# A change to a kernel

A Trainium2 kernel in raw Bass. Each change is traced through the code before it is run; then its result is given, and at the end why.

## The inputs

From the reference program:

~~~python
kernel_name = 'mk_sandwich_d1_jaxref_r8_04eed4'
_drawn_inputs = setup_inputs
def setup_inputs(seed: int=0):
    np.random.seed(seed)
    _w = jnp.asarray
    def _L0_attn_setup():
        import jax, jax.numpy as jnp
        import numpy as np
        D_MODEL = 128
        NUM_HEADS = 16
        D_K = D_MODEL // NUM_HEADS
        B, S = (4, 256)
        key = jax.random.key(seed)
        k1, k2, k3 = jax.random.split(key, 3)
        x = jax.random.normal(k1, (B, S, D_MODEL), dtype=jnp.float32)
        w_qkv = jax.random.normal(k2, (3, NUM_HEADS, D_K, D_MODEL), dtype=jnp.float32) / np.sqrt(D_MODEL)
        w_o = jax.random.normal(k3, (D_MODEL, D_MODEL), dtype=jnp.float32) / np.sqrt(D_MODEL)
        return {'x': x, 'w_qkv': w_qkv, 'w_o': w_o}
    _L0_attn_in = _L0_attn_setup()
    def _L0_ffn_setup():
        import jax, jax.numpy as jnp
        import numpy as np
        D_MODEL = 128
        DEPTH = 8
        M = 2 ** DEPTH
        N_INTERNAL = M - 1
        B, T = (8, 512)
        def _leaf_probs(gate):
            BT = gate.shape[0]
            lp = jnp.ones((BT, M), dtype=gate.dtype)
            for level in range(DEPTH):
                n = 2 ** level
                half = M // (2 * n)
                g = gate[:, n - 1:2 * n - 1]
                f = jnp.stack([1.0 - g, g], axis=-1)
                f = jnp.broadcast_to(f[..., None], (BT, n, 2, half))
                lp = lp * f.reshape(BT, M)
            return lp
        key = jax.random.key(seed)
        ks = jax.random.split(key, 7)
        x = jax.random.normal(ks[0], (B, T, D_MODEL), dtype=jnp.float32)
        Wq = jax.random.normal(ks[1], (D_MODEL, D_MODEL), dtype=jnp.float32) * 0.02
        routers = jax.random.normal(ks[2], (N_INTERNAL, D_MODEL), dtype=jnp.float32) * 0.02
        leaf_keys = jax.random.normal(ks[3], (M, D_MODEL), dtype=jnp.float32) * 0.02
        leaf_values = jax.random.normal(ks[4], (M, D_MODEL), dtype=jnp.float32) * 0.02
        Wout_w = jax.random.normal(ks[5], (D_MODEL, D_MODEL), dtype=jnp.float32) * 0.02
        Wout_b = jax.random.normal(ks[6], (D_MODEL,), dtype=jnp.float32) * 0.02
        return {'x': x, 'Wq': Wq, 'routers': routers, 'leaf_keys': leaf_keys, 'leaf_values': leaf_values, 'Wout_w': Wout_w, 'Wout_b': Wout_b}
    _L0_ffn_in = _L0_ffn_setup()
    _d = {'L0_attn_x': _L0_attn_in['x'], 'L0_attn_w_qkv': _L0_attn_in['w_qkv'], 'L0_attn_w_o': _L0_attn_in['w_o'], 'L0_ffn_Wq': _L0_ffn_in['Wq'], 'L0_ffn_routers': _L0_ffn_in['routers'], 'L0_ffn_leaf_keys': _L0_ffn_in['leaf_keys'], 'L0_ffn_leaf_values': _L0_ffn_in['leaf_values'], 'L0_ffn_Wout_w': _L0_ffn_in['Wout_w'], 'L0_ffn_Wout_b': _L0_ffn_in['Wout_b']}
    _x0 = _d['L0_attn_x']
    _d['L0_attn_x'] = jax.random.normal(jax.random.fold_in(jax.random.key(seed), 1), (32, 256, 128), dtype=_x0.dtype)
    del _x0
    return _d
def setup_inputs(seed=0):
    import zlib
    import numpy as np
    out = dict(_drawn_inputs(seed))
    spreads = {}
    factors = {'L0_ffn_Wq': 8.0,
     'L0_ffn_routers': 8.0,
     'L0_ffn_leaf_values': 7.314,
     'L0_ffn_Wout_w': 7.051}
    for name, (base, spread) in spreads.items():
        noise = np.random.default_rng([zlib.crc32(name.encode()), seed]).standard_normal(out[name].shape)
        drawn = base * np.exp(spread * noise) if base else spread * noise
        out[name] = jnp.asarray(drawn.astype(out[name].dtype))
    for name, factor in factors.items():
        out[name] = (out[name] * factor).astype(out[name].dtype)
    return out
~~~

## The kernel

This version passes the check below. Parts that the changes do not touch are left out, as marked.

~~~python
from contextlib import ExitStack
import numpy as np
import concourse.bass as bass
from concourse import mybir
ALU = mybir.AluOpType
ACT = mybir.ActivationFunctionType
AX_X = mybir.AxisListType.X
F32 = mybir.dt.float32
BF16 = mybir.dt.bfloat16
BATCHES, SEQ, D = 32, 256, 128
HEADS, DK = 16, 8
TILE = 128
PAIRS = HEADS // 2
LEVELS = 8
NODES = 2**LEVELS - 1
GATES = NODES + 1
HALF = 2 ** (LEVELS - 1)
# ... lines 18 to 20 left out
STACK = len(PARTS) * 2 * DK
MROWS = 3
BANK = 512
UNITS = 12
# ... lines 25 to 31 stand in the diff
T_MAX = 27
J_M, T_MROWS = 40, 41
T_EXP = 46
T_CAUSAL0, T_CAUSAL1 = 47, 48
T_PV = 51
# ... lines 37 to 43 stand in the diff
J_LPT, J_RET = 85, 95
T_LN4_STATS, T_LN4_NORM, T_OUT, T_STORE = 96, 98, 99, 100
MISC_JOBS = (J_XT, J_QK, J_V, J_M, J_O[0], J_O[1], J_OT, J_Y, J_X1T, J_Z, J_LPT, J_RET)
LAST = T_STORE // SLOTS
# ... lines 48 to 51 left out
class Batch:
    def __init__(self, turn, at):
# ... lines 54 to 57 left out
        self.two, self.four = at % 2, at % 4
    def has(self, back):
        return self.least >= back
    def count(self, per, plus):
        return self.turn * (TURN * per) + (self.at * per + plus)
    def turns_of(self, ring, per, back=0):
        return self.turn * (TURN // ring * per) + ((self.at - back) // ring + 1) * per
# ... lines 65 to 68 left out
    def batch(self, slot, time):
        if (time - slot) % SLOTS:
            return None
        b = Batch(self.turn, self.at - (time - slot) // SLOTS)
        return b if b.live else None
# ... lines 74 to 81 left out
def sandwich_kernel(nc, x, w_qkv, w_o, Wq, routers, leaf_keys, leaf_values, Wout_w, Wout_b, out):
    x_v = x.rearrange("b (t p) d -> b p t d", p=TILE)
    out_v = out.rearrange("b (t p) d -> b p t d", p=TILE)
    with ExitStack() as ctx:
        def sb(name, shape, dt=F32):
            return ctx.enter_context(nc.sbuf_tensor(name, shape, dt))
        def sem(name):
            return ctx.enter_context(nc.semaphore(name))
        misc = [ctx.enter_context(nc.psum_tensor(f"misc{i}", [128, BANK], F32)) for i in range(2)]
        smax = [ctx.enter_context(nc.psum_tensor(f"smax{i}", [128, BANK], F32)) for i in range(2)]
        sexp = [ctx.enter_context(nc.psum_tensor(f"sexp{i}", [128, BANK], F32)) for i in range(2)]
# ... lines 93 to 98 left out
        eps = sb("eps", [128, 2])
        zero2 = sb("zero2", [128, 2])
        wraw = sb("wraw", [128, 9, 128])
        wT = sb("wT", [128, 9, 128])
        rraw = sb("rraw", [127, 128])
        rT = sb("rT", [128, GATES])
        wqk = sb("wqk", [128, 2, 128])
# ... lines 106 to 112 stand in the diff
        biasb = sb("biasb", [128, 128], BF16)
        xin = [sb(f"xin{i}", [128, 2, 128]) for i in range(2)]
        xn = [sb(f"xn{i}", [128, 2, 128]) for i in range(2)]
        xT = [sb(f"xT{i}", [128, 256]) for i in range(2)]
        parts = [sb(f"parts{i}", [128, 6, 256], BF16) for i in range(2)]
        rest = [sb(f"rest{i}", [128, 2, 256]) for i in range(2)]
        qsec = [sb(f"qsec{i}", [128, 3, 2, 256], BF16) for i in range(2)]
# ... lines 120 to 122 left out
        mx = [sb(f"mx{i}", [128, HEADS, 2]) for i in range(2)]
        mrest = [sb(f"mrest{i}", [32, 128]) for i in range(2)]
        mparts = [sb(f"mparts{i}", [32, 3, 128], BF16) for i in range(2)]
        probs = [sb(f"probs{i}", [128, UNITS, BANK]) for i in range(2)]
        oraw = [sb(f"oraw{i}", [128, 2, BANK]) for i in range(2)]
        rden = [sb(f"rden{i}", [128, 2, HEADS]) for i in range(2)]
        onorm = [sb(f"onorm{i}", [128, 2, HEADS, DK]) for i in range(2)]
        oT = [sb(f"oT{i}", [128, 256]) for i in range(2)]
        y = [sb(f"y{i}", [128, 2, 128]) for i in range(2)]
        yn = [sb(f"yn{i}", [128, 2, 128]) for i in range(2)]
        xres = [sb(f"xres{i}", [128, 2, 128]) for i in range(2)]
        x1 = [sb(f"x1{i}", [128, 2, 128]) for i in range(4)]
        x1n = [sb(f"x1n{i}", [128, 2, 128]) for i in range(2)]
        x1T = [sb(f"x1T{i}", [128, 256]) for i in range(2)]
        u = [sb(f"u{i}", [128, 2, GATES]) for i in range(2)]
        tree = [sb(f"tree{i}", [128, 2, 256]) for i in range(2)]
        right = [sb(f"right{i}", [128, 2, HALF]) for i in range(2)]
        lpT = [sb(f"lpT{i}", [128, 2, 2, 128]) for i in range(2)]
        ret = [sb(f"ret{i}", [128, 2, 128]) for i in range(2)]
        retn = [sb(f"retn{i}", [128, 2, 128]) for i in range(2)]
        outb = [sb(f"outb{i}", [128, 2, 128]) for i in range(2)]
        stats = [[sb(f"stats{k}_{i}", [128, 2, 6]) for i in range(2)] for k in range(4)]
# ... lines 145 to 150 stand in the diff
        bias_loaded = sem("bias_loaded")
        bias_placed = sem("bias_placed")
        zeroed = sem("zeroed")
        const_ready = sem("const_ready")
        vset = sem("vset")
        w_turned = sem("w_turned")
# ... lines 157 to 162 stand in the diff
        x_loaded = [sem(f"x_loaded{i}") for i in range(2)]
        xres_loaded = [sem(f"xres_loaded{i}") for i in range(2)]
        stacked = [sem(f"stacked{i}") for i in range(4)]
        mrows_in = [sem(f"mrows_in{i}") for i in range(2)]
        stored = [sem(f"stored{i}") for i in range(2)]
        stats_done = [sem(f"stats_done{k}") for k in range(4)]
        mv_ready = [sem(f"mv_ready{k}") for k in range(4)]
        rstd_step = [sem(f"rstd_step{k}") for k in range(4)]
        xn_ready = sem("xn_ready")
        xT_ps = sem("xT_ps")
# ... lines 173 to 178 left out
        lo_ready = sem("lo_ready")
        qsec_ready = sem("qsec_ready")
        v_ready = sem("v_ready")
        smax_ps = sem("smax_ps")
        max_done = sem("max_done")
        m_ps = sem("m_ps")
        m_step = sem("m_step")
# ... lines 186 to 191 left out
        rden_ready = sem("rden_ready")
        onorm_ready = sem("onorm_ready")
        oT_ps = sem("oT_ps")
        oT_ready = sem("oT_ready")
        y_ps = sem("y_ps")
        y_ready = sem("y_ready")
        yn_ready = sem("yn_ready")
        x1_ready = sem("x1_ready")
        x1n_ready = sem("x1n_ready")
        x1T_ps = sem("x1T_ps")
        x1T_ready = sem("x1T_ready")
        z_ps = sem("z_ps")
        u_ready = sem("u_ready")
        tree_step = sem("tree_step")
        lpT_ps = sem("lpT_ps")
        lpT_ready = sem("lpT_ready")
        ret_ps = sem("ret_ps")
        ret_ready = sem("ret_ready")
        retn_ready = sem("retn_ready")
        out_ready = sem("out_ready")
        TREE = 2 * (LEVELS - 1) + 1
        w_src = [w_qkv[i].rearrange("h k m -> (h k) m") for i in range(3)] + [
            w_o, Wout_w, Wq, routers[0:128, :], leaf_values[0:128, :], leaf_values[128:256, :]]
        W_Q, W_K, W_V, W_O, W_OUT, W_FQ, W_R0, W_L0, W_L1 = range(9)
        block = ctx.enter_context(nc.Block())
        @block.sync
        def _(sp):
# ... lines 219 to 224 left out
            for st in steps(sp):
                for slot in range(SLOTS):
# ... lines 227 to 232 left out
                    if b:
                        if b.has(4):
                            sp.wait_ge(sexp_ps, b.count(UNITS, -3 * UNITS))
                        for j, (_, part) in enumerate(PARTS):
# ... lines 237 to 242 left out
                            sp.dma_start(kd[b.four][16 * j:16 * j + 16, :, :],
                                         parts[b.two][:, 5 - part, :]).then_inc(stacked[b.four], 16)
                        sp.wait_ge(qsec_ready, b.count(2, 2))
                        for j, (part, _) in enumerate(PARTS):
                            sp.dma_start(qs[b.four][16 * j:16 * j + 16, :, :, :].rearrange("p h s t -> p h (s t)"),
                                         qsec[b.two][:, part, :, :].rearrange("p s t -> p (s t)")
                                         ).then_inc(stacked[b.four], 16)
                    b = st.batch(slot, T_MROWS)
                    if b:
                        sp.wait_ge(m_step, b.count(4, 4))
                        for j in range(MROWS):
                            sp.dma_start(qs[b.four][STACK + j:STACK + j + 1, :, :, :].rearrange("p h s t -> p (h s t)"),
                                         mparts[b.two][:, j, :]).then_inc(mrows_in[b.two], 16)
                    b = st.batch(slot, T_RELOAD)
                    if b:
                        if b.has(2):
# ... lines 259 to 267 left out
        def _(pool):
# ... lines 269 to 273 left out
            nc.gpsimd.memset(eps[:, :], EPS).then_inc(zeroed, 1)
# ... lines 275 to 277 left out
                                    base=0, pattern=[[-1, 128]], channel_multiplier=1).then_inc(const_ready, 1)
            nc.gpsimd.affine_select(out=identb[:, :], in_=identb[:, :], compare_op=ALU.not_equal, fill=1.0,
                                    base=0, pattern=[[-1, 128]], channel_multiplier=1).then_inc(const_ready, 1)
            nc.gpsimd.affine_select(out=mask[:, :], in_=mask[:, :], compare_op=ALU.is_ge, fill=MASKED,
# ... lines 282 to 296 stand in the diff
                    pool.wait_ge(step, b.count(4, 3))
                    nc.gpsimd.tensor_tensor(nmr[k][two][:, :], zero2[:, :], mr[k][two][:, :],
                                            ALU.subtract).then_inc(step, 1)
# ... lines 300 to 303 left out
                                        pattern=[[0, 4], [1, 128]], channel_multiplier=-1
                                        ).then_inc(causal_done, 1)
            for st in steps(pool):
# ... lines 307 to 313 stand in the diff
                        nc.gpsimd.tensor_tensor(parts[b.two][:, 2:4, :], rest[b.two][:, :, :],
                                                parts[b.two][:, 1:5:3, :], ALU.subtract).then_inc(lo_ready, 1)
                    for g in range(4):
# ... lines 317 to 320 left out
                        b = st.batch(slot, T_CAUSAL1 + 3 * g)
                        if b:
                            causal(b, 3 * g + 3, probs[b.two][:, 3 * g + 2, :].rearrange(
# ... lines 324 to 330 stand in the diff
                        pool.wait_ge(xres_loaded[b.two], b.turns_of(2, 16))
                        nc.gpsimd.tensor_tensor(x1[b.four][:, :, :], xres[b.two][:, :, :], yn[b.two][:, :, :],
# ... lines 333 to 342 stand in the diff
                        if b.has(2):
                            pool.wait_ge(stored[b.two], b.turns_of(2, 16, 2))
                        nc.gpsimd.tensor_tensor(outb[b.two][:, :, :], x1[b.four][:, :, :], retn[b.two][:, :, :],
                                                ALU.add).then_inc(out_ready, 1)
        @block.scalar
        def _(act):
            def copy(dst, src):
                return nc.scalar.activation(dst, src, ACT.Copy)
            act.wait_ge(w_turned, 1)
            copy(wT[:, W_V, :], misc[0][:, 256:384]).then_inc(w_copied, 1)
            for j in (W_Q, W_K):
                copy(wqk[:, j, :].rearrange("p (a d h) -> p a d h", a=2, d=DK),
                     misc[0][:, 128 * j:128 * j + 128].rearrange("p (h a d) -> p a d h", a=2, d=DK)
                     ).then_inc(w_copied, 1)
            copy(wT[:, W_O, :], misc[0][:, 384:512]).then_inc(w_copied, 1)
            act.wait_ge(w_turned, 2)
            copy(rT[:, 0:128], misc[1][:, 0:128]).then_inc(w_copied, 1)
            copy(wT[:, W_L0:W_L1 + 1, :].rearrange("p a n -> p (a n)"), misc[1][:, 128:384]).then_inc(w_copied, 1)
            copy(wT[:, W_OUT, :], misc[1][:, 384:512]).then_inc(w_copied, 1)
            act.wait_ge(w_turned, 3)
# ... lines 363 to 375 stand in the diff
                        if b.has(2):
                            act.wait_ge(v_ps, b.count(1, -1))
                        copy(xT[b.two][:, :], misc[slot % 2][:, 0:256]).then_inc(xT_ready, 1)
                    b = st.batch(slot, J_QK)
                    if b:
                        act.wait_ge(qk_ps, b.count(1, 1))
                        if b.has(2):
                            act.wait_ge(stacked[(b.four + 2) % 4], b.turns_of(4, 16 * 12, 2))
                        copy(parts[b.two][:, 0::5, :], misc[slot % 2][:, :].rearrange("p (a n) -> p a n", a=2)
                             ).then_inc(hi_ready, 1)
                    b = st.batch(slot, T_QK_LOW)
                    if b:
                        act.wait_ge(rest_ready, b.count(1, 1))
                        copy(parts[b.two][:, 1:5:3, :], rest[b.two][:, :, :]).then_inc(mid_ready, 1)
                    b = st.batch(slot, J_V)
                    if b:
                        act.wait_ge(v_ps, b.count(1, 1))
                        if b.has(4):
# ... lines 394 to 396 left out
                        copy(vaug[b.four][:, :, :, 0:DK],
                             misc[slot % 2][:, 0:256].rearrange("p (t h d) -> p t h d", t=2, d=DK)
                             ).then_inc(v_ready, 1)
                    for g in (1, 3):
                        b = st.batch(slot, T_PV + 3 * g)
                        if b:
                            act.wait_ge(pv_ps, b.count(4, g + 1))
                            if b.has(2):
# ... lines 405 to 407 left out
                    if b:
                        act.wait_ge(oT_ps, b.count(1, 1))
                        if b.has(2):
                            act.wait_ge(y_ps, b.count(1, -1))
                        copy(oT[b.two][:, :], misc[slot % 2][:, 0:256]).then_inc(oT_ready, 1)
# ... lines 413 to 426 stand in the diff
                        if b.has(2):
                            act.wait_ge(z_ps, b.count(1, -1))
                        copy(x1T[b.two][:, :], misc[slot % 2][:, 0:256]).then_inc(x1T_ready, 1)
                    b = st.batch(slot, J_Z)
                    if b:
                        act.wait_ge(z_ps, b.count(1, 1))
                        if b.has(2):
                            act.wait_ge(tree_step, b.count(TREE, -TREE))
                        nc.scalar.activation(u[b.two][:, :, :].rearrange("p t n -> p (t n)"), misc[slot % 2][:, :],
                                             ACT.Tanh, scale=0.5).then_inc(u_ready, 1)
                    b = st.batch(slot, J_LPT)
                    if b:
                        act.wait_ge(lpT_ps, b.count(1, 1))
                        if b.has(2):
                            act.wait_ge(ret_ps, b.count(1, -1))
                        copy(lpT[b.two][:, :, :, :].rearrange("p t a n -> p (t a n)"), misc[slot % 2][:, :]
                             ).then_inc(lpT_ready, 1)
# ... lines 444 to 457 stand in the diff
                            act.wait_ge(sexp_ps, b.count(UNITS, n + 1))
                            if b.has(2):
                                act.wait_ge(pv_ps, b.count(4, -8 + n // 3 + 1))
                            nc.scalar.activation(probs[b.two][:, n, :], sexp[n % 2][:, :], ACT.Exp,
                                                 scale=float(DK) ** -0.5).then_inc(exp_done, 1)
        @block.vector
        def _(dve):
# ... lines 465 to 467 left out
            for i in range(2):
                nc.vector.memset(qsec[i][:, :, :, :], 0.0).then_inc(vset, 1)
            nc.vector.memset(biasb[:, :], 0.0).then_inc(vset, 1)
            nc.vector.memset(wg[:, NODES:GATES], 0.0).then_inc(vset, 1)
            dve.wait_ge(vset, 12)
# ... lines 473 to 516 stand in the diff
                        if b.has(2):
                            dve.wait_ge(lo_ready, b.count(1, -1))
# ... lines 519 to 600 stand in the diff
                            g, kind = n // 3, n % 3
# ... lines 602 to 616 stand in the diff
                return nc.tensor.matmul(dst, lhsT, rhs, start=start, stop=stop, skip_group_check=True)
            pe.wait_ge(const_ready, 6)
            pe.wait_ge(w_loaded, 160)
            for j in range(4):
                last = nc.tensor.transpose(misc[0][:, 128 * j:128 * j + 128], wraw[:, j, :], ident[:, :])
            last.then_inc(w_turned, 1)
            for j, w in enumerate((W_R0, W_L0, W_L1, W_OUT)):
                last = nc.tensor.transpose(misc[1][:, 128 * j:128 * j + 128], wraw[:, w, :], ident[:, :])
            last.then_inc(w_turned, 1)
            nc.tensor.transpose(smax[0][:, 0:127], rraw[:, :], ident[0:127, 0:127]).then_inc(w_turned, 1)
            pe.wait_ge(w_copied, 8)
            mm(smax[1][:, 0:NODES], wraw[:, W_FQ, :], rT[:, 0:NODES], True, True).then_inc(w_fused, 1)
            leaves = wT[:, W_L0:W_L1 + 1, :].rearrange("p a n -> p (a n)")
            mm(sexp[0][:, 0:128], leaves[:, 0::2], wT[:, W_OUT, :], True, True)
            mm(sexp[0][:, 128:256], leaves[:, 1::2], wT[:, W_OUT, :], True, True).then_inc(w_fused, 1)
# ... lines 632 to 634 left out
            def causal_mask(dst, heads):
                mm(dst, identb[:, :], mask[:, :].unsqueeze(1).broadcast_to([128, heads, 128]), True, False)
            misc_read = {J_XT: (xT_ready, 1, 1), J_QK: (rest_ready, 1, 1), J_V: (v_ready, 1, 1), J_M: (m_step, 4, 2),
                         J_O[0]: (onorm_ready, 2, 1), J_O[1]: (onorm_ready, 2, 2), J_OT: (oT_ready, 1, 1),
                         J_Y: (y_ready, 1, 1), J_X1T: (x1T_ready, 1, 1), J_Z: (u_ready, 1, 1),
                         J_LPT: (lpT_ready, 1, 1), J_RET: (ret_ready, 1, 1)}
            for st in steps(pe):
                for slot in range(SLOTS):
                    bank = misc[slot % 2]
# ... lines 644 to 652 left out
                    if b:
                        pe.wait_ge(xn_ready, b.count(2, 2))
                        for t in range(2):
                            last = nc.tensor.transpose(bank[:, 128 * t:128 * t + 128], xn[b.two][:, t, :], ident[:, :])
                        last.then_inc(xT_ps, 1)
                    b = st.batch(slot, J_QK)
                    if b:
                        pe.wait_ge(xT_ready, b.count(1, 1))
                        for j in range(2):
                            last = mm(bank[:, 256 * j:256 * j + 256], wqk[:, j, :], xT[b.two][:, :], True, True)
                        last.then_inc(qk_ps, 1)
                    b = st.batch(slot, J_V)
                    if b:
                        for t in range(2):
                            last = mm(bank[:, 128 * t:128 * t + 128], xT[b.two][:, 128 * t:128 * t + 128],
                                      wT[:, W_V, :], True, True)
                        last.then_inc(v_ps, 1)
                    b = st.batch(slot, J_M)
                    if b:
                        pe.wait_ge(max_done, b.count(UNITS, UNITS))
                        nc.tensor.transpose(bank[0:32, 0:128], mx[b.two][:, :, :].rearrange("p h t -> p (h t)"),
                                            ident[:, :]).then_inc(m_ps, 1)
                    for x in range(2):
                        b = st.batch(slot, J_O[x])
                        if b:
                            pe.wait_ge(oraw_ready, b.count(2, x + 1))
                            for t in range(2):
                                for g in range(2):
                                    last = nc.tensor.transpose(bank[:, 256 * t + 128 * g:256 * t + 128 * g + 128],
                                                               oraw[b.two][:, x, 256 * g + 128 * t:256 * g + 128 * t + 128],
                                                               ident[:, :])
                            last.then_inc(o_ps, 1)
                    b = st.batch(slot, J_OT)
                    if b:
                        pe.wait_ge(onorm_ready, b.count(2, 2))
                        for t in range(2):
                            last = nc.tensor.transpose(bank[:, 128 * t:128 * t + 128],
                                                       onorm[b.two][:, t, :, :].rearrange("p h d -> p (h d)"), ident[:, :])
                        last.then_inc(oT_ps, 1)
                    b = st.batch(slot, J_Y)
                    if b:
# ... lines 694 to 700 stand in the diff
                        pe.wait_ge(x1n_ready, b.count(2, 2))
                        for t in range(2):
                            last = nc.tensor.transpose(bank[:, 128 * t:128 * t + 128], x1n[b.two][:, t, :], ident[:, :])
                        last.then_inc(x1T_ps, 1)
                    b = st.batch(slot, J_Z)
                    if b:
                        pe.wait_ge(x1T_ready, b.count(1, 1))
                        for t in range(2):
                            last = mm(bank[:, GATES * t:GATES * t + GATES], x1T[b.two][:, 128 * t:128 * t + 128],
                                      wg[:, :], True, True)
                        last.then_inc(z_ps, 1)
                    b = st.batch(slot, J_LPT)
                    if b:
                        pe.wait_ge(tree_step, b.count(TREE, TREE))
                        for t in range(2):
                            nc.tensor.transpose(bank[:, 256 * t:256 * t + 128], tree[b.two][:, t, HALF:2 * HALF], ident[:, :])
                            last = nc.tensor.transpose(bank[:, 256 * t + 128:256 * t + 256], right[b.two][:, t, :], ident[:, :])
                        last.then_inc(lpT_ps, 1)
                    b = st.batch(slot, J_RET)
                    if b:
                        pe.wait_ge(lpT_ready, b.count(1, 1))
                        mm(bank[:, 0:256], onesb[:, :], biasb[:, :].unsqueeze(1).broadcast_to([128, 2, 128]), True, False)
                        for t in range(2):
                            mm(bank[:, 128 * t:128 * t + 128], lpT[b.two][:, t, 0, :], lva[:, :], False, False)
                            last = mm(bank[:, 128 * t:128 * t + 128], lpT[b.two][:, t, 1, :], lvb[:, :], False, True)
                        last.then_inc(ret_ps, 1)
                    for n in range(UNITS):
                        b = st.batch(slot, T_EXP + n)
                        if b:
                            g, kind = n // 3, n % 3
                            if n == 0:
                                pe.wait_ge(mrows_in[b.two], b.turns_of(2, 48))
                            if n >= 2 or b.has(1):
                                pe.wait_ge(exp_done, b.count(UNITS, n - 1))
                            S, Q, K = sexp[n % 2], qs[b.four], kd[b.four]
                            if kind < 2:
                                hp = 2 * g + kind
                                last = mm(S[:, :], K[0:STACK + MROWS, hp, 0:128],
# ... lines 739 to 745 left out
                    for n in range(UNITS):
                        b = st.batch(slot, T_MAX + n)
                        if b:
# ... lines 749 to 753 left out
                            S, Q, K = smax[n % 2], qs[b.four], kd[b.four]
# ... lines 755 to 767 left out
                    for g in range(4):
                        b = st.batch(slot, T_PV + 3 * g)
                        if b:
# ... lines 771 to 776 left out
                            O = pvps[g // 2]
# ... lines 778 to 805 left out
~~~

## The check

Each version is built for the chip and then run in the instruction-level simulator with its race detector on. The run must end, and the outputs must be finite and agree with the reference within bounds. A version can fail by a data race, a semaphore race, a deadlock, NaN or inf, wrong values, a read of memory that it has not written, or a refusal by the build. The simulator fills memory that was never written with NaN and refuses most reads of bytes that still belong to an earlier tile.

## Change 1, to the kernel above

~~~diff
--- before.py
+++ after.py
@@ -25,7 +25,7 @@
 SLOTS = 12
 TURN = 4
 T_LOAD = 0
-T_LN1_STATS, T_LN1_NORM = 6, 8
+T_LN1_STATS, T_LN1_NORM = 7, 10
 J_XT = 12
 J_QK, T_QK_REST, T_QK_LOW, T_STACK = 14, 15, 16, 18
 J_V = 15
@@ -37,7 +37,7 @@
 T_RELOAD = 60
 J_O = (58, 65)
 J_OT, J_Y = 67, 69
-T_LN2_STATS, T_LN2_NORM, T_X1 = 70, 72, 73
+T_LN2_STATS, T_LN2_NORM, T_X1 = 70, 71, 72
 T_LN3_STATS, T_LN3_NORM = 74, 76
 J_X1T, J_Z = 78, 80
 T_TREE = 81
@@ -106,7 +106,11 @@
         wg = sb("wg", [128, GATES])
         lva = sb("lva", [128, 128])
         lvb = sb("lvb", [128, 128])
-        lvd = sb("lvd", [128, 128])
+        lvd = sb("lvd", [128, 3, 128])
+        woc = sb("woc", [128, 128])
+        cstats = sb("cstats", [128, 4, 6])
+        cmean = sb("cmean", [128, 4, 2])
+        bias_c = sb("bias_c", [1, 128])
         bias0 = sb("bias0", [1, 128])
         bias_r = sb("bias_r", [1, 2, 128])
         bias_p = sb("bias_p", [1, 3, 128], BF16)
@@ -145,6 +149,8 @@
         mv = [[sb(f"mv{k}_{i}", [128, 2, 2]) for i in range(2)] for k in range(4)]
         vare = [[sb(f"vare{k}_{i}", [128, 2]) for i in range(2)] for k in range(4)]
         rstd = [[sb(f"rstd{k}_{i}", [128, 2]) for i in range(2)] for k in range(4)]
+        msq = [[sb(f"msq{k}_{i}", [128, 2]) for i in range(2)] for k in range(4)]
+        square = sb("square", [128, 2, 128])
         mr = [[sb(f"mr{k}_{i}", [128, 2]) for i in range(2)] for k in range(4)]
         nmr = [[sb(f"nmr{k}_{i}", [128, 2]) for i in range(2)] for k in range(4)]
         w_loaded = sem("w_loaded")
@@ -157,6 +163,7 @@
         w_copied = sem("w_copied")
         w_fused = sem("w_fused")
         lv_step = sem("lv_step")
+        centre_step = sem("centre_step")
         w_ready = sem("w_ready")
         bias_step = sem("bias_step")
         buffers_set = sem("buffers_set")
@@ -282,15 +289,17 @@
                                     base=0, pattern=[[-1, 128]], channel_multiplier=1).then_inc(const_ready, 1)
             nc.gpsimd.affine_select(out=onesb[:, :], in_=onesb[:, :], compare_op=ALU.is_ge, fill=1.0,
                                     base=-3, pattern=[[0, 128]], channel_multiplier=1).then_inc(const_ready, 1)
-            def rstd_of(k, b, steps_each):
+            def rstd_of(k, b):
+                two, step = b.two, rstd_step[k]
+                steps_each = 4 if k == 0 else 2
                 pool.wait_ge(mv_ready[k], b.count(2, 2))
-                two, step = b.two, rstd_step[k]
-                nc.gpsimd.tensor_tensor(vare[k][two][:, :], mv[k][two][:, :, 1], eps[:, :],
+                variance = msq[k][two][:, :] if k in (1, 3) else mv[k][two][:, :, 1]
+                nc.gpsimd.tensor_tensor(vare[k][two][:, :], variance, eps[:, :],
                                         ALU.add).then_inc(step, 1)
                 pool.wait_ge(step, b.count(steps_each, 1))
                 nc.gpsimd.tensor_tensor(rstd[k][two][:, :], vare[k][two][:, :], neghalf[:, :],
                                         ALU.pow).then_inc(step, 1)
-                if steps_each == 4:
+                if k == 0:
                     pool.wait_ge(step, b.count(4, 2))
                     nc.gpsimd.tensor_tensor(mr[k][two][:, :], mv[k][two][:, :, 0], rstd[k][two][:, :],
                                             ALU.mult).then_inc(step, 1)
@@ -307,7 +316,7 @@
                 for slot in range(SLOTS):
                     b = st.batch(slot, T_LN1_STATS)
                     if b:
-                        rstd_of(0, b, 2)
+                        rstd_of(0, b)
                     b = st.batch(slot, T_QK_LOW)
                     if b:
                         pool.wait_ge(mid_ready, b.count(1, 1))
@@ -324,7 +333,7 @@
                                 "p (h s) -> p h s", h=4))
                     b = st.batch(slot, T_LN2_STATS)
                     if b:
-                        rstd_of(1, b, 4)
+                        rstd_of(1, b)
                     b = st.batch(slot, T_X1)
                     if b:
                         pool.wait_ge(yn_ready, b.count(2, 2))
@@ -333,10 +342,10 @@
                                                 ALU.add).then_inc(x1_ready, 1)
                     b = st.batch(slot, T_LN3_STATS)
                     if b:
-                        rstd_of(2, b, 2)
+                        rstd_of(2, b)
                     b = st.batch(slot, T_LN4_STATS)
                     if b:
-                        rstd_of(3, b, 4)
+                        rstd_of(3, b)
                     b = st.batch(slot, T_OUT)
                     if b:
                         pool.wait_ge(retn_ready, b.count(2, 2))
@@ -363,13 +372,26 @@
             copy(rT[:, 128:NODES], smax[0][:, 0:127]).then_inc(w_copied, 1)
             act.wait_ge(w_fused, 1)
             copy(wg[:, 0:NODES], smax[1][:, 0:NODES]).then_inc(w_ready, 1)
-            def normalise(k, b, dst, src):
+            def mean_squares(k, b, src):
                 for t in range(2):
-                    nc.scalar.activation(dst[b.two][:, t, :], src[b.two][:, t, :], ACT.Identity,
-                                         bias=nmr[k][b.two][:, t:t + 1], scale=rstd[k][b.two][:, t:t + 1]
-                                         ).then_inc(yn_ready if k == 1 else retn_ready, 1)
+                    nc.scalar.activation(square[:, t, :], src[:, 128 * t:128 * t + 128], ACT.Square,
+                                         scale=float(D) ** -0.5, accum_out=msq[k][b.two][:, t:t + 1]
+                                         ).then_inc(mv_ready[k], 1)
+            def scale_rows(k, b, dst, src, ready):
+                for t in range(2):
+                    nc.scalar.activation(dst[:, t, :], src[:, t, :], ACT.Copy, scale=rstd[k][b.two][:, t:t + 1]
+                                         ).then_inc(ready, 1)
             for st in steps(act):
                 for slot in range(SLOTS):
+                    b = st.batch(slot, T_LN1_NORM)
+                    if b:
+                        act.wait_ge(rstd_step[0], b.count(4, 4))
+                        if b.has(2):
+                            act.wait_ge(xT_ps, b.count(1, -1))
+                        for t in range(2):
+                            nc.scalar.activation(xn[b.two][:, t, :], xin[b.two][:, t, :], ACT.Identity,
+                                                 bias=nmr[0][b.two][:, t:t + 1], scale=rstd[0][b.two][:, t:t + 1]
+                                                 ).then_inc(xn_ready, 1)
                     b = st.batch(slot, J_XT)
                     if b:
                         act.wait_ge(xT_ps, b.count(1, 1))
@@ -413,14 +435,16 @@
                     b = st.batch(slot, J_Y)
                     if b:
                         act.wait_ge(y_ps, b.count(1, 1))
+                        mean_squares(1, b, misc[slot % 2])
                         copy(y[b.two][:, :, :].rearrange("p t n -> p (t n)"), misc[slot % 2][:, 0:256]
                              ).then_inc(y_ready, 1)
                     b = st.batch(slot, T_LN2_NORM)
                     if b:
-                        act.wait_ge(rstd_step[1], b.count(4, 4))
+                        act.wait_ge(rstd_step[1], b.count(2, 2))
                         if b.has(2):
                             act.wait_ge(x1_ready, b.count(1, -1))
-                        normalise(1, b, yn, y)
+                        act.wait_ge(y_ready, b.count(1, 1))
+                        scale_rows(1, b, yn[b.two], y[b.two], yn_ready)
                     b = st.batch(slot, J_X1T)
                     if b:
                         act.wait_ge(x1T_ps, b.count(1, 1))
@@ -444,14 +468,16 @@
                     b = st.batch(slot, J_RET)
                     if b:
                         act.wait_ge(ret_ps, b.count(1, 1))
+                        mean_squares(3, b, misc[slot % 2])
                         copy(ret[b.two][:, :, :].rearrange("p t n -> p (t n)"), misc[slot % 2][:, 0:256]
                              ).then_inc(ret_ready, 1)
                     b = st.batch(slot, T_LN4_NORM)
                     if b:
-                        act.wait_ge(rstd_step[3], b.count(4, 4))
+                        act.wait_ge(rstd_step[3], b.count(2, 2))
                         if b.has(2):
                             act.wait_ge(out_ready, b.count(1, -1))
-                        normalise(3, b, retn, ret)
+                        act.wait_ge(ret_ready, b.count(1, 1))
+                        scale_rows(3, b, retn[b.two], ret[b.two], retn_ready)
                     for n in range(UNITS):
                         b = st.batch(slot, T_EXP + n)
                         if b:
@@ -473,44 +499,68 @@
             for i in range(4):
                 last = nc.vector.memset(vaug[i][:, :, :, DK:DK + 1], 1.0)
             last.then_inc(buffers_set, 1)
+            centred = [0]
+            def centre(dst, src, rows):
+                n = centred[0]
+                centred[0] += 1
+                nc.vector.bn_stats(cstats[0:rows, n, :], src).then_inc(centre_step, 1)
+                dve.wait_ge(centre_step, 3 * n + 1)
+                nc.vector.bn_aggr(cmean[0:rows, n, :], cstats[0:rows, n, :]).then_inc(centre_step, 1)
+                dve.wait_ge(centre_step, 3 * n + 2)
+                nc.vector.tensor_scalar(dst, src, cmean[0:rows, n, 0:1], None, ALU.subtract).then_inc(centre_step, 1)
+                dve.wait_ge(centre_step, 3 * n + 3)
             dve.wait_ge(bias_loaded, 16)
+            centre(bias_c[:, :], bias0[:, :], 1)
             for j in range(3):
-                src = bias0[:, :] if j == 0 else bias_r[:, j - 1, :]
+                src = bias_c[:, :] if j == 0 else bias_r[:, j - 1, :]
                 nc.vector.tensor_copy(bias_p[:, j, :], src).then_inc(bias_step, 1)
                 if j < 2:
                     dve.wait_ge(bias_step, 2 * j + 1)
                     nc.vector.tensor_tensor(bias_r[:, j, :], src, bias_p[:, j, :], ALU.subtract).then_inc(bias_step, 1)
                     dve.wait_ge(bias_step, 2 * j + 2)
+            dve.wait_ge(w_copied, 4)
+            centre(woc[:, :], wT[:, W_O, :], 128)
             dve.wait_ge(w_fused, 2)
-            nc.vector.tensor_scalar(lva[:, :], sexp[0][:, 0:128], 0.5 ** (LEVELS - 1), None, ALU.mult).then_inc(lv_step, 1)
-            nc.vector.tensor_scalar(lvd[:, :], sexp[0][:, 128:256], 0.5 ** LEVELS, None, ALU.mult).then_inc(lv_step, 1)
+            nc.vector.tensor_scalar(lvd[:, 0, :], sexp[0][:, 0:128], 0.5 ** (LEVELS - 1), None, ALU.mult).then_inc(lv_step, 1)
+            nc.vector.tensor_scalar(lvd[:, 1, :], sexp[0][:, 128:256], 0.5 ** LEVELS, None, ALU.mult).then_inc(lv_step, 1)
             dve.wait_ge(lv_step, 2)
-            nc.vector.scalar_tensor_tensor(out=lvb[:, :], in0=lva[:, :], scalar=-0.5, in1=lvd[:, :],
+            centre(lva[:, :], lvd[:, 0, :], 128)
+            centre(lvd[:, 2, :], lvd[:, 1, :], 128)
+            nc.vector.scalar_tensor_tensor(out=lvb[:, :], in0=lva[:, :], scalar=-0.5, in1=lvd[:, 2, :],
                                            op0=ALU.mult, op1=ALU.add).then_inc(w_ready, 1)
             def stats_of(k, b, src):
-                two = b.two
                 for t in range(2):
-                    nc.vector.bn_stats(stats[k][two][:, t, :], src[:, t, :]).then_inc(stats_done[k], 1)
+                    nc.vector.bn_stats(stats[k][b.two][:, t, :], src[:, t, :]).then_inc(stats_done[k], 1)
+            def aggregate(k, b):
                 for t in range(2):
                     dve.wait_ge(stats_done[k], b.count(2, t + 1))
                     dve.nop(nofuse=True)
-                    nc.vector.bn_aggr(mv[k][two][:, t, :], stats[k][two][:, t, :]).then_inc(mv_ready[k], 1)
-            def normalise(k, b, dst, src, ready):
-                for t in range(2):
-                    nc.vector.tensor_scalar(dst[:, t, :], src[:, t, :], mv[k][b.two][:, t, 0:1],
-                                            rstd[k][b.two][:, t:t + 1], ALU.subtract, ALU.mult).then_inc(ready, 1)
+                    nc.vector.bn_aggr(mv[k][b.two][:, t, :], stats[k][b.two][:, t, :]).then_inc(mv_ready[k], 1)
+            def tree_level(b, k):
+                U, L, n = u[b.two], tree[b.two], 2**k
+                if k == 0:
+                    dve.wait_ge(u_ready, b.count(1, 1))
+                    if b.has(2):
+                        dve.wait_ge(lpT_ps, b.count(1, -1))
+                    nc.vector.tensor_scalar(L[:, :, 2:3], U[:, :, 0:1], -1.0, 1.0, ALU.mult, ALU.add
+                                            ).then_inc(tree_step, 1)
+                    nc.vector.tensor_scalar(L[:, :, 3:4], U[:, :, 0:1], 1.0, None, ALU.add).then_inc(tree_step, 1)
+                    return
+                dve.wait_ge(tree_step, b.count(TREE, 2 * k))
+                if k < LEVELS - 1:
+                    nc.vector.scalar_tensor_tensor(
+                        out=L[:, :, 2 * n:4 * n:2], in0=U[:, :, n - 1:2 * n - 1], scalar=1.0,
+                        in1=L[:, :, n:2 * n], op0=ALU.subtract, op1=ALU.mult, reverse0=True).then_inc(tree_step, 1)
+                dst = L[:, :, 2 * n + 1:4 * n:2] if k < LEVELS - 1 else right[b.two][:, :, :]
+                nc.vector.scalar_tensor_tensor(
+                    out=dst, in0=U[:, :, n - 1:2 * n - 1], scalar=1.0,
+                    in1=L[:, :, n:2 * n], op0=ALU.add, op1=ALU.mult).then_inc(tree_step, 1)
             for st in steps(dve):
                 for slot in range(SLOTS):
                     b = st.batch(slot, T_LN1_STATS)
                     if b:
                         dve.wait_ge(x_loaded[b.two], b.turns_of(2, 16))
                         stats_of(0, b, xin[b.two])
-                    b = st.batch(slot, T_LN1_NORM)
-                    if b:
-                        dve.wait_ge(rstd_step[0], b.count(2, 2))
-                        if b.has(2):
-                            dve.wait_ge(xT_ps, b.count(1, -1))
-                        normalise(0, b, xn[b.two], xin[b.two], xn_ready)
                     b = st.batch(slot, T_QK_REST)
                     if b:
                         dve.wait_ge(hi_ready, b.count(1, 1))
@@ -519,82 +569,31 @@
                         nc.vector.tensor_tensor(rest[b.two][:, :, :],
                                                 misc[J_QK % 2][:, :].rearrange("p (a n) -> p a n", a=2),
                                                 parts[b.two][:, 0::5, :], ALU.subtract).then_inc(rest_ready, 1)
-                    b = st.batch(slot, T_STACK)
-                    if b:
-                        dve.wait_ge(lo_ready, b.count(1, 1))
-                        for ab in range(2):
-                            rows = slice(64 * ab, 64 * ab + 64)
-                            nc.vector.tensor_copy(qsec[b.two][rows, :, ab, :], parts[b.two][rows, 0:3, :]
-                                                  ).then_inc(qsec_ready, 1)
                     b = st.batch(slot, J_M)
                     if b:
-                        two, src = b.two, misc[slot % 2][0:32, 0:128]
                         dve.wait_ge(m_ps, b.count(1, 1))
                         if b.has(2):
-                            dve.wait_ge(mrows_in[two], b.turns_of(2, 48, 2))
-                        nc.vector.tensor_copy(mparts[two][:, 0, :], src).then_inc(m_step, 1)
-                        dve.wait_ge(m_step, b.count(4, 1))
-                        nc.vector.tensor_tensor(mrest[two][:, :], src, mparts[two][:, 0, :], ALU.subtract
-                                                ).then_inc(m_step, 1)
+                            dve.wait_ge(mrows_in[b.two], b.turns_of(2, 48, 2))
+                        nc.vector.tensor_copy(mparts[b.two][:, 0, :], misc[J_M % 2][0:32, 0:128]).then_inc(m_step, 1)
+                    b = st.batch(slot, J_M + 1)
+                    if b:
                         dve.wait_ge(m_step, b.count(4, 2))
-                        nc.vector.tensor_copy(mparts[two][:, 1, :], mrest[two][:, :]).then_inc(m_step, 1)
-                        dve.wait_ge(m_step, b.count(4, 3))
-                        nc.vector.tensor_tensor(mparts[two][:, 2, :], mrest[two][:, :], mparts[two][:, 1, :],
-                                                ALU.subtract).then_inc(m_step, 1)
+                        nc.vector.tensor_copy(mparts[b.two][:, 1, :], mrest[b.two][:, :]).then_inc(m_step, 1)
                     for x in range(2):
                         b = st.batch(slot, J_O[x])
                         if b:
-                            o = misc[slot % 2][:, :].rearrange("p (t h c) -> p t h c", t=2, h=8)
-                            den = rden[b.two][:, :, 8 * x:8 * x + 8]
                             dve.wait_ge(o_ps, b.count(2, x + 1))
-                            nc.vector.reciprocal(den, o[:, :, :, DK]).then_inc(rden_ready, 1)
-                            dve.wait_ge(rden_ready, b.count(2, x + 1))
-                            if b.has(2):
-                                dve.wait_ge(oT_ps, b.count(1, -1))
-                            nc.vector.tensor_tensor(onorm[b.two][:, :, 8 * x:8 * x + 8, :], o[:, :, :, 0:DK],
-                                                    den.unsqueeze(3).broadcast_to([128, 2, 8, DK]), ALU.mult
-                                                    ).then_inc(onorm_ready, 1)
-                    b = st.batch(slot, T_LN2_STATS)
-                    if b:
-                        dve.wait_ge(y_ready, b.count(1, 1))
-                        stats_of(1, b, y[b.two])
+                            nc.vector.reciprocal(rden[b.two][:, :, 8 * x:8 * x + 8],
+                                                 misc[slot % 2][:, :].rearrange("p (t h c) -> p t h c", t=2, h=8)[:, :, :, DK]
+                                                 ).then_inc(rden_ready, 1)
                     b = st.batch(slot, T_LN3_STATS)
                     if b:
                         dve.wait_ge(x1_ready, b.count(1, 1))
                         stats_of(2, b, x1[b.four])
-                    b = st.batch(slot, T_LN3_NORM)
-                    if b:
-                        dve.wait_ge(rstd_step[2], b.count(2, 2))
-                        if b.has(2):
-                            dve.wait_ge(x1T_ps, b.count(1, -1))
-                        normalise(2, b, x1n[b.two], x1[b.four], x1n_ready)
-                    b = st.batch(slot, T_TREE)
-                    if b:
-                        U, L = u[b.two], tree[b.two]
-                        dve.wait_ge(u_ready, b.count(1, 1))
-                        if b.has(2):
-                            dve.wait_ge(lpT_ps, b.count(1, -1))
-                        nc.vector.tensor_scalar(L[:, :, 2:3], U[:, :, 0:1], -1.0, 1.0, ALU.mult, ALU.add
-                                                ).then_inc(tree_step, 1)
-                        nc.vector.tensor_scalar(L[:, :, 3:4], U[:, :, 0:1], 1.0, None, ALU.add).then_inc(tree_step, 1)
-                        for k in range(1, LEVELS - 1):
-                            n = 2**k
-                            dve.wait_ge(tree_step, b.count(TREE, 2 * k))
-                            nc.vector.scalar_tensor_tensor(
-                                out=L[:, :, 2 * n:4 * n:2], in0=U[:, :, n - 1:2 * n - 1], scalar=1.0,
-                                in1=L[:, :, n:2 * n], op0=ALU.subtract, op1=ALU.mult, reverse0=True
-                            ).then_inc(tree_step, 1)
-                            nc.vector.scalar_tensor_tensor(
-                                out=L[:, :, 2 * n + 1:4 * n:2], in0=U[:, :, n - 1:2 * n - 1], scalar=1.0,
-                                in1=L[:, :, n:2 * n], op0=ALU.add, op1=ALU.mult).then_inc(tree_step, 1)
-                        dve.wait_ge(tree_step, b.count(TREE, TREE - 1))
-                        nc.vector.scalar_tensor_tensor(
-                            out=right[b.two][:, :, :], in0=U[:, :, HALF - 1:NODES], scalar=1.0,
-                            in1=L[:, :, HALF:2 * HALF], op0=ALU.add, op1=ALU.mult).then_inc(tree_step, 1)
-                    b = st.batch(slot, T_LN4_STATS)
-                    if b:
-                        dve.wait_ge(ret_ready, b.count(1, 1))
-                        stats_of(3, b, ret[b.two])
+                    for k in range(0, LEVELS, 2):
+                        b = st.batch(slot, T_TREE + k // 2)
+                        if b:
+                            tree_level(b, k)
                     for n in range(UNITS):
                         b = st.batch(slot, T_MAX + n)
                         if b:
@@ -602,15 +601,57 @@
                             if b.has(2):
                                 dve.wait_ge(m_ps, b.count(1, -1))
                             dve.wait_ge(smax_ps, b.count(UNITS, n + 1))
-                            if kind == 0:
-                                nc.vector.tensor_reduce(mx[b.two][:, 4 * g:4 * g + 4, 0],
-                                                        smax[n % 2][:, :].rearrange("p (h t) -> p h t", h=4),
-                                                        AX_X, ALU.max).then_inc(max_done, 1)
-                            else:
-                                h = 4 * g + 2 * (kind - 1)
-                                nc.vector.tensor_reduce(mx[b.two][:, h:h + 2, 1],
-                                                        smax[n % 2][:, :].rearrange("p (h t) -> p h t", h=2),
-                                                        AX_X, ALU.max).then_inc(max_done, 1)
+                            heads = 4 if kind == 0 else 2
+                            h = 4 * g if kind == 0 else 4 * g + 2 * (kind - 1)
+                            nc.vector.tensor_reduce(mx[b.two][:, h:h + heads, min(kind, 1)],
+                                                    smax[n % 2][:, :].rearrange("p (h t) -> p h t", h=heads),
+                                                    AX_X, ALU.max).then_inc(max_done, 1)
+                    b = st.batch(slot, T_LN1_STATS)
+                    if b:
+                        aggregate(0, b)
+                    b = st.batch(slot, J_M)
+                    if b:
+                        dve.wait_ge(m_step, b.count(4, 1))
+                        nc.vector.tensor_tensor(mrest[b.two][:, :], misc[J_M % 2][0:32, 0:128], mparts[b.two][:, 0, :],
+                                                ALU.subtract).then_inc(m_step, 1)
+                    b = st.batch(slot, J_M + 1)
+                    if b:
+                        dve.wait_ge(m_step, b.count(4, 3))
+                        nc.vector.tensor_tensor(mparts[b.two][:, 2, :], mrest[b.two][:, :], mparts[b.two][:, 1, :],
+                                                ALU.subtract).then_inc(m_step, 1)
+                    for x in range(2):
+                        b = st.batch(slot, J_O[x])
+                        if b:
+                            dve.wait_ge(rden_ready, b.count(2, x + 1))
+                            if b.has(2):
+                                dve.wait_ge(oT_ps, b.count(1, -1))
+                            nc.vector.tensor_tensor(onorm[b.two][:, :, 8 * x:8 * x + 8, :],
+                                                    misc[slot % 2][:, :].rearrange("p (t h c) -> p t h c", t=2, h=8)[:, :, :, 0:DK],
+                                                    rden[b.two][:, :, 8 * x:8 * x + 8].unsqueeze(3).broadcast_to([128, 2, 8, DK]),
+                                                    ALU.mult).then_inc(onorm_ready, 1)
+                    b = st.batch(slot, T_LN3_STATS)
+                    if b:
+                        aggregate(2, b)
+                    b = st.batch(slot, T_LN3_NORM)
+                    if b:
+                        dve.wait_ge(rstd_step[2], b.count(2, 2))
+                        if b.has(2):
+                            dve.wait_ge(x1T_ps, b.count(1, -1))
+                        for t in range(2):
+                            nc.vector.tensor_scalar(x1n[b.two][:, t, :], x1[b.four][:, t, :], mv[2][b.two][:, t, 0:1],
+                                                    rstd[2][b.two][:, t:t + 1], ALU.subtract, ALU.mult).then_inc(x1n_ready, 1)
+                    for k in range(1, LEVELS, 2):
+                        b = st.batch(slot, T_TREE + k // 2)
+                        if b:
+                            tree_level(b, k)
+                    b = st.batch(slot, T_STACK)
+                    if b:
+                        dve.wait_ge(lo_ready, b.count(1, 1))
+                        for ab in range(2):
+                            rows = slice(64 * ab, 64 * ab + 64)
+                            for part in range(3):
+                                last = nc.vector.tensor_copy(qsec[b.two][rows, part, ab, :], parts[b.two][rows, part, :])
+                            last.then_inc(qsec_ready, 1)
         @block.tensor
         def _(pe):
             def mm(dst, lhsT, rhs, start, stop):
@@ -694,7 +735,7 @@
                         pe.wait_ge(oT_ready, b.count(1, 1))
                         for t in range(2):
                             last = mm(bank[:, 128 * t:128 * t + 128], oT[b.two][:, 128 * t:128 * t + 128],
-                                      wT[:, W_O, :], True, True)
+                                      woc[:, :], True, True)
                         last.then_inc(y_ps, 1)
                     b = st.batch(slot, J_X1T)
                     if b:
~~~

### Trace

1. Hunks in order.
 - Times: LN1 stats/norm become 7/10, LN2 norm/X1 become 71/72.
 - SBUF: `lvd` becomes [128,3,128]; `woc`, `cstats`, `cmean`, `bias_c`, `msq`, `square` are new; semaphore `centre_step` is new.
 - Pool `rstd_of`: four steps only for k=0; `msq` is the variance for k=1,3.
 - ACT: LN1 normalise moves here; `mean_squares` reads misc banks; `scale_rows` replaces the biased normalise.
 - DVE: constants are centred; `tree_level` and split M and O pieces run before and after the max loop, `aggregate` and the stack copies after it.
 - PE: `J_Y` uses `woc`.

2. Does centring make the mean-square a variance? y is `oT` times `wT[:, W_O, :]`, whose free axis is the output axis; `centre` subtracts each row's free-axis mean, so every row of y has mean zero. For ret, `lva = centre(lvd0)`, `lvb = -0.5*lva + centre(lvd1)`, and the bias is centred before its three-way split. All summands have zero mean. Square with scale 128^-0.5 summed over 128 columns is the mean of squares. The arithmetic agrees.

3. Centre counts. n=0 (bias, one row): increments 1, 2, 3, waits 1, 2, 3. n=3: waits 10, 11, 12. Each bn_aggr, pointer scalar and later reader has a wait after its producer; the Trainium skill's Vector engine page says that the DRAIN after each op does not make a same-engine read-after-write safe. `cstats` and `cmean` have four slots for the four calls: bias, woc, lva, lvd2. `bias_c` is complete at 3 before `tensor_copy`.

4. Who writes `wT[:, W_O, :]` before `centre(woc...)`? ACT's copies increment `w_copied` for V, Q, K, then O, so `wait_ge(w_copied, 4)` includes it. ACT needs only `w_turned` 1 for these, so there is no cycle. PE reads `woc`, `lva`, `lvb` much later; the wait lines after `w_fused` are left out, but `J_M` waits `max_done`, which DVE increments only after its setup, and J_Y and J_RET come downstream of that. This closes.

5. `rstd_of` counts. k=0: increments 1, 2, 3, 4 with waits count(4,1), (4,2), (4,3); ACT waits count(4,4). k=1,2,3: two increments, consumers wait count(2,2). For batch 0 that is 2, for batch 31 it is 64. `mv_ready[1]` and `[3]` now get two increments per batch from ACT only; the DVE stats for those k are removed. Consistent.

6. LN1 on ACT. Are `xin` bytes ordered for ACT, which waits on no `x_loaded`? DVE waited for it, then stats, aggregate, Pool, and `rstd_step[0]` at 4(b+1): transitive. `xn` reuse waits `xT_ps` of b-2. Can Pool overwrite `nmr[0][two]` at b+2 while ACT reads for b? DVE's T_QK_REST for b (time 15) waits `hi_ready`, downstream of xn; DVE's stats for b+2 run at 31, then `mv_ready`, then Pool. Ordered. The SP reload wait is left out; `xn_ready` still gets two increments per batch.

7. `square` is one buffer for k=1 and 3 and all batches. Is the write-after-write ordered? J_Y is slot 9, LN2_NORM slot 11, J_RET slot 11, LN4_NORM slot 2. In slot 11 ACT's code puts LN2_NORM before J_RET, and it waits `rstd_step[1]`, which follows both `mv_ready[1]` increments of the slot 9 squares. Before the next slot 9, LN4_NORM in slot 2 waits `rstd_step[3]`. Every rewrite is separated by a wait on the previous write. Nothing reads `square`.

8. `msq[k][two]`: ACT's write for b+2 follows its wait on `rstd_step[k]` of b, so Pool's read is over. `rstd[1]`: Pool waits `yn_ready` of b at T_X1 before b+2; `rstd[3]` likewise at T_OUT. `y` and `ret` are read after explicit `y_ready`/`ret_ready` waits on ACT; the overwrite two batches later is behind J_X1T's `x1T_ps` for y. For ret, ACT's queue is strict FIFO and LN4_NORM of b+1 waits on increments issued after the reads of b. Closed.

9. PSUM: the squares read `misc[1]` (slots 9 and 11) before the copy on the same engine. PE's next use of that bank waits `y_ready` or `ret_ready`, attached to the later copy on the FIFO ACT queue. No other engine reads those jobs.

10. ACT operands. Square with a PSUM source and SBUF accumulator output, and Copy with a [128,1] scale pointer: the skill's ScalarE page gives the instruction scale pointers and an accumulator output. A Copy with a pointer scale has no bias pointer. Whether the builder restricts this form is not stated; nothing printed shows a refusal.

11. M split. Slot 4: copy (1), later wait 1 and subtract (2). Slot 5: wait 2, copy (3), later wait 3, subtract (4). SP in slot 5 waits 4. The second phase names `misc[J_M % 2]`, bank 0, and PE's next bank 0 job in slot 6 waits step 2. Between phases DVE waits `smax_ps` for n=1 of b+1, which PE issues in slot 4, before its slot 6 wait. No cycle. The O split at slots 10 and 5 also finishes before PE's bank reuse at slots 0 and 7; PE's max unit in those slots is issued earlier.

12. Tree. Times 81 to 84, pairs (0,1), (2,3), (4,5), (6,7). Level 0 gives 2, level 1 waits 2 and gives 4, level 6 waits 12 and gives 14, level 7 waits 14 and gives 15 = TREE. J_LPT at 85 waits 15. Level 6 fills L[128:256]; level 7 reads it into `right`. The next batch starts at 93, so counts never interleave.

13. Waits across engines. Pool slot 7 needs DVE's aggregate at the end of slot 7, after max n=4; PE issues that unit before its slot 7 PV, and the earlier PVs need earlier Pool causals. ACT slot 10 needs Pool slot 7; Pool slot 10 needs ACT slot 9; ACT slot 11 needs Pool slot 10; Pool slot 0 needs ACT slot 11; DVE slot 2 needs Pool slot 0; Pool slot 2 needs the end of DVE slot 2. All edges go forward.

14. Stack. Three copies per half, the increment on the third; DVE completes in order and `qsec_ready` still gets two per batch. Regions and partitions match the old copy. `parts` and `qsec` reuse hang on ACT's `stacked` wait, as the loop still issues it. Merged max reductions index the same `mx` columns: kind 0 gives column 0, kinds 1 and 2 column 1.

15. Weighing: no printed line leaves an access unordered, a count off, or an operand unwritten. The riskiest new access is the shared `square`, closed by `act.wait_ge(rstd_step[1], b.count(2, 2))` before J_RET and its LN4 counterpart. The remaining doubt is the ACT operand forms. The forecast is a pass.

Verdict before the run: it passes the check (chance of passing: 86 in 100).

### Result

The version passed the check.

## Why change 1 passed

A near version failed with a data race:

~~~text
RaceCondition: Single-core race (core 0)
READ(y1) without proper synchronization with prior op WRITE(y1) which is Activation instruction #1076, but this READ is only synchronized with Activation instructions through #1075.
Prior Instruction I-2476 : ACT Activation out=[dt.float32@y1_set:[[256, 128], [1, 256]]] in=[dt.float32@misc1_set:[[512, 128], [1, 256]], 0, 1, 0] func=ActivationFunctionType.Copy  update:S[y_ready]++1
Current Instruction I-2479 : ACT Activation wait:S[x1_ready]>=30 out=[dt.float32@yn1_set:[[256, 128], [1, 128]]] in=[dt.float32@y1_set:[[256, 128], [1, 128]], 0, dt.float32@rstd1_1_set:[[2, 128], [1, 1]], 0] func=ActivationFunctionType.Copy  update:S[yn_ready]++1
~~~

From that version to this one:

~~~diff
--- before.py
+++ after.py
@@ -444,4 +444,5 @@
                         if b.has(2):
                             act.wait_ge(x1_ready, b.count(1, -1))
+                        act.wait_ge(y_ready, b.count(1, 1))
                         scale_rows(1, b, yn[b.two], y[b.two], yn_ready)
                     b = st.batch(slot, J_X1T)
@@ -476,4 +477,5 @@
                         if b.has(2):
                             act.wait_ge(out_ready, b.count(1, -1))
+                        act.wait_ge(ret_ready, b.count(1, 1))
                         scale_rows(3, b, retn[b.two], ret[b.two], retn_ready)
                     for n in range(UNITS):
@@ -648,6 +650,7 @@
                         for ab in range(2):
                             rows = slice(64 * ab, 64 * ab + 64)
-                            nc.vector.tensor_copy(qsec[b.two][rows, :, ab, :].bitcast(F32),
-                                                  parts[b.two][rows, 0:3, :].bitcast(F32)).then_inc(qsec_ready, 1)
+                            for part in range(3):
+                                last = nc.vector.tensor_copy(qsec[b.two][rows, part, ab, :], parts[b.two][rows, part, :])
+                            last.then_inc(qsec_ready, 1)
         @block.tensor
         def _(pe):
~~~

The easiest break was in the second normalisation. In the change, ACT first runs `mean_squares(1, b, misc[slot % 2])`, whose accumulator outputs increment `mv_ready[1]`, and only then issues `copy(y[b.two]...)` with `y_ready`. Pool's `rstd_of` starts from `mv_ready`, so in the message's batch, the last one (31), ACT's later `act.wait_ge(rstd_step[1], b.count(2, 2))` proves the squares finished and says nothing about the copy behind them.

The near version had only that wait and the `x1_ready` wait. Its message names the pair: the Copy I-2476 writes `y1` and updates `y_ready`, and the Copy I-2479 reads `y1` while ordered with Activation instructions only through #1075, one short of #1076. Both are on ACT, so queue order did not count for the checker.

The passing version adds `act.wait_ge(y_ready, b.count(1, 1))` before `scale_rows`, and `act.wait_ge(ret_ready, b.count(1, 1))` for the matching `ret` path, whose fault no run shows separately. The deciding rule, that queue order on ACT does not by itself order a write and a later read of the same bytes, comes from the message; the Trainium skill's Vector engine page measures stale reads for DVE and for a ScalarE accumulator output used as the next `scale`, not for this tensor input.

The stack copy also differs between the versions; the message does not concern it.

The trace in hindsight. Step 8 decided it, with "`y` and `ret` are read after explicit `y_ready`/`ret_ready` waits on ACT", though in passing; step 15 named the shared `square` as riskiest instead, and the message points to `y`.

Step 7 is right that `square` is protected. Step 11 is right that "DVE waits `smax_ps` for n=1 of b+1" between the two phases: `T_MAX` is 27, `J_M` is 40 and batches are 12 slots apart, so slot 4 of batch b is time 28 of b+1, which is its n=1.

Step 13 is false where it speaks of PE's "slot 7 PV": `T_PV + 3 * g` is 51, 54, 57 and 60, which are slots 3, 6, 9 and 0, so PE has no PV unit in slot 7. Its conclusion does not need one, and what the PV units wait for stands in left-out lines. The pass settles step 10's doubt about the builder and simulator accepting Square with an accumulator and Copy with a pointer scale; it settles nothing about the chip.

To carry over. When a statistic moves to an instruction issued before the copy of the same data, check that a wait of the reader covers the copy, for instance a wait on the copy's own semaphore: the statistic's own increment does not cover it, even on one engine.
